# A change to a kernel

A Trainium2 kernel in raw Bass. Each change is traced through the code before it is run; then its result is given, and at the end why.

## The inputs

From the reference program:

~~~python
kernel_name = 'mk_metaformer_d2_conv_nhwc128_3f5a04'
~~~

The reference program's inputs, by name, type and shape:

~~~text
x: float32 [32, 56, 56, 128]
L0_conv_rpb_table: float32 [169, 4]
L0_conv_w_qkv: float32 [384, 128]
L0_conv_w_proj: float32 [128, 128]
L0_conv_b_proj: float32 [128]
L0_ffn_router_w: float32 [128, 8]
L0_ffn_router_b: float32 [8]
L0_ffn_expert_w: float32 [8, 128, 128]
L0_ffn_expert_b: float32 [8, 128]
L1_conv_Wf: float32 [128, 260]
L1_conv_bf: float32 [260]
L1_conv_k0: float32 [3, 3, 1, 128]
L1_conv_k1: float32 [5, 5, 1, 128]
L1_conv_k2: float32 [7, 7, 1, 128]
L1_conv_Wh: float32 [128, 128]
L1_conv_bh: float32 [128]
L1_conv_gamma: float32 [128]
L1_conv_beta: float32 [128]
L1_conv_Wp: float32 [128, 128]
L1_conv_bp: float32 [128]
L1_ffn_W: float32 [128, 128]
L1_ffn_V: float32 [128, 128]
L1_ffn_gamma: float32 [128]
L1_ffn_beta: float32 [128]
~~~

## The kernel

This version passes the check below. Parts that the changes do not touch are left out, as marked.

~~~python
from contextlib import ExitStack
import concourse.bass as bass
from concourse import mybir
F32 = mybir.dt.float32
ALU = mybir.AluOpType
ACT = mybir.ActivationFunctionType
AX = mybir.AxisListType
P = 128
C = 128
IMG = 56
PIX = IMG * IMG
WS = 7
SHIFT = 3
WTOK = WS * WS
HEADS = 4
# ... lines 16 to 18 left out
BANK = 512
MANY = 1 << 20
class Step:
    def __init__(self, loop, unroll, off):
        self.loop, self.unroll, self.off = loop, unroll, off
        self.is_static = isinstance(loop, int)
    def __add__(self, k):
        return Step(self.loop, self.unroll, self.off + k)
    def __sub__(self, k):
        return self + -k
    def val(self, scale=1, plus=0):
        return self.loop * (self.unroll * scale) + (self.off * scale + plus)
    def slot(self, n):
        assert self.unroll % n == 0
        return self.off % n
    def turn(self, n, scale=1, plus=0):
        return self.loop * (self.unroll // n * scale) + (self.off // n * scale + plus)
# ... lines 36 to 48 left out
def hold(eng, sem, value, ticks):
    eng.wait_ge(sem, value)
    eng.sem_inc(ticks, 1)
class Stage:
    def __init__(self, nc, name):
        self.nc, self.name, self.ctx, self.used = nc, name, ExitStack(), []
    def sb(self, name, shape):
        return self.ctx.enter_context(self.nc.sbuf_tensor(f"{self.name}_{name}", shape, F32))
    def ps(self, name, shape):
        return self.ctx.enter_context(self.nc.psum_tensor(f"{self.name}_{name}", shape, F32))
    def sem(self, name):
        self.used.append(self.ctx.enter_context(self.nc.semaphore(f"{self.name}_{name}")))
        return self.used[-1]
    def sems(self, name, n):
        return [self.sem(f"{name}{i}") for i in range(n)]
    def clear(self):
        with self.nc.Block() as block:
            @block.gpsimd
            def _(pool):
# ... lines 68 to 72 left out
def dram(ap, offset, dims):
    return bass.AP(ap.tensor, offset, [list(d) for d in dims])
def row_to_all(ap, n, offset=0):
    return dram(ap, offset, [(0, P), (1, n)])
def attention_stage(nc, B, x_win, w_qkv_t, w_proj_t, b_proj, rpb_rev, shift_mask, ident, x1):
    N = B * 8
    PAIRS, W = 4, 8
    SCALE = float(HD) ** -0.5
    EPS = 1e-6
    U = 8
    S = Stage(nc, "att")
    with S.ctx:
# ... lines 85 to 97 left out
        xnT = S.sb("xnT", [C, W * WTOK])
# ... lines 99 to 114 left out
        ticks = S.sem("ticks")
# ... lines 116 to 147 left out
        def _(sp):
# ... lines 149 to 151 left out
            SIDE = 2 * WS - 1
            for h in range(HEADS):
                for r1 in range(WS):
                    off = h * SIDE * SIDE + (WS - 1 - r1) * SIDE + WS - 1
                    sp.dma_start(dram(rel_dram, (h * WTOK + r1 * WS) * WTOK, [(WS, WS), (WTOK, WS), (1, WS)]),
                                 dram(rpb_rev, off, [(SIDE, WS), (-1, WS), (1, WS)])).then_inc(rel_spread, 16)
            sp.wait_ge(rel_spread, 16 * HEADS * WS)
            sp.wait_ge(rel_zero, 1)
            for base in (0, 64):
                sp.dma_start(relb[base:base + WTOK, :, :],
                             dram(rel_dram, 0, [(WTOK, WTOK), (WTOK * WTOK, HEADS), (1, WTOK)])).then_inc(rel_in, 16)
# ... lines 163 to 168 left out
            def step(n, first, last):
# ... lines 170 to 177 left out
                for odd in range(2):
                    for part in range(2):
                        at = part * IMG * 28 * C + n.off % 8 * WTOK * 4 * C + odd * C
# ... lines 181 to 189 left out
        def _(pool):
# ... lines 191 to 197 left out
            def norm(n):
# ... lines 199 to 204 left out
                pool.sem_inc(ticks, 1)
# ... lines 206 to 212 left out
            def step(n, first, last):
# ... lines 214 to 216 left out
                if last < -2:
                    if first >= 2:
                        pool.wait_ge(xT_out, n.val(1, -1))
                        pool.sem_inc(ticks, 1)
# ... lines 221 to 223 left out
        def _(act):
# ... lines 225 to 230 left out
            def qk(n):
                act.wait_ge(f1_full, n.val(2, 1))
                act.activation(qT[:], pf[:, 1, 0:W * WTOK], ACT.Copy, scale=SCALE).then_inc(q_out, 1)
# ... lines 234 to 238 left out
            def probs_by_key(n):
                for half in range(2):
                    act.wait_ge(turned[half], n.val(1, 1))
                    copy(prT[:, half, :, :].rearrange("t q i -> t (q i)"), pb[:, half, :]).then_inc(prT_out[half], 1)
# ... lines 243 to 270 left out
        def _(dve):
# ... lines 272 to 283 left out
            def layer_stats(n):
                a, s = n.slot(4), n.slot(8)
                dve.wait_ge(x_in[s], n.turn(8, 32, 32))
# ... lines 287 to 320 left out
            def step(n, first, last):
# ... lines 322 to 326 left out
                if last < -3:
                    if first >= 1:
                        dve.wait_ge(normed, n.val())
                        dve.sem_inc(ticks, 1)
# ... lines 331 to 338 left out
        def _(pe):
# ... lines 340 to 342 left out
            def turn(n, first):
                pe.wait_ge(normed, n.val(1, 1))
                if first >= 1:
                    pe.wait_ge(k_out, n.val())
                for t in range(PAIRS):
                    ins = pe.transpose(pf[:, 0, t * P:(t + 1) * P], xn[:, n.slot(4), t, :], idn[:])
                ins.then_inc(f0_full, 1)
            def qk(n, first):
# ... lines 351 to 353 left out
                pe.matmul(pf[:, 1, 0:W * WTOK], wqkv[:, 0:C], xnT[:], start=True, stop=True).then_inc(f1_full, 1)
                pe.matmul(pf[:, 0, 0:W * WTOK], wqkv[:, C:2 * C], xnT[:], start=True, stop=True).then_inc(f0_full, 1)
# ... lines 356 to 375 left out
            def turn_probs(n, first):
# ... lines 377 to 379 left out
                for half in range(2):
                    if half == 1 and first >= 1:
                        hold(pe, x1_ready, n.val(), ticks)
                    for pair in range(PAIRS):
                        at = pair * HEADS + 2 * half
                        ins = pe.transpose(pb[:, half, pair * P:(pair + 1) * P],
                                           pr[:, at:at + 2, :].rearrange("p h j -> p (h j)"), idn[:])
                    ins.then_inc(turned[half], 1)
            def attend(n):
# ... lines 389 to 391 left out
                for w in range(W):
                    pair, i0 = w // 2, (w % 2) * 64
# ... lines 394 to 429 left out
def expert_stage(nc, B, x1, router_w, router_b, expert_w, expert_b, erank, ident, x2, kernels, gvec_dram, group_dram, rows_dram):
# ... lines 431 to 434 left out
    E = EXPERTS
# ... lines 436 to 439 left out
    U = 4
    S = Stage(nc, "moe")
    with S.ctx:
# ... lines 443 to 455 left out
        xnT = S.sb("xnT", [C, 2, T, P])
# ... lines 457 to 459 left out
        one = S.sb("one", [P, 2, T, E])
        best = S.sb("best", [P, 2, T])
        top = S.sb("top", [P, 2, T])
        gap = S.sb("gap", [P, T])
        share = S.sb("share", [P, 2, T])
        part = S.sb("part", [P, 2, T, E])
# ... lines 466 to 475 left out
        ticks = S.sem("ticks")
# ... lines 477 to 498 left out
        def _(sp):
            for dst, src in ((idn[:], ident), (wr[:], router_w), (wr_last[:], row_to_all(router_w, E, (C - 1) * E)),
                             (we[:], dram(expert_w, 0, [(C, C), (C * C, E), (1, C)])),
                             (we_last[:], dram(expert_w, (C - 1) * C, [(0, C), (C * C, E), (1, C)])), (rank[:], erank)):
                sp.dma_start(dst, src).then_inc(const_in, 16)
            sp.wait_ge(centred, 2)
            sp.dma_start(wr[C - 1:C, :], dram(router_b, 0, [(E, 1), (1, E)])).then_inc(const_in, 16)
            sp.dma_start(we[C - 1:C, :, :], dram(expert_b, 0, [(E * C, 1), (C, E), (1, C)])).then_inc(const_in, 16)
# ... lines 507 to 509 left out
            def taps(first, last):
# ... lines 511 to 516 left out
                if first == 3:
                    sp.wait_ge(gvec_out, 16)
                    sp.dma_start(dram(group_dram, 0, [(G_ALL, 2 * QUAD), (1, G_ALL)]),
                                 dram(gvec_dram, 0, [(G_ALL, 2 * QUAD), (1, G_ALL)])).then_inc(group_in, 16)
# ... lines 521 to 540 left out
        def _(pool):
# ... lines 542 to 545 left out
            def scale(n, first):
# ... lines 547 to 587 left out
        def _(act):
            def front(n, first):
                if first >= 1:
                    act.wait_ge(expert_done[0], n.val(T, -T))
                    act.sem_inc(ticks, 1)
                for b, (t0, t1) in enumerate(HALVES):
                    act.wait_ge(turned[b], n.val(1, 1))
                    act.activation(xnT[:, n.slot(2), t0:t1, :], px[:, b, 0:(t1 - t0) * P], ACT.Copy).then_inc(xT_out[b], 1)
# ... lines 596 to 602 left out
            def shares(n):
                act.wait_ge(routing, n.val(ROUTE_OPS, GAP_READY))
                act.activation(share[:, 0, :], gap[:], ACT.Sigmoid, scale=-1.0)
                act.activation(share[:, 1, :], gap[:], ACT.Sigmoid).then_inc(shares_ready, 1)
            def pick(n, t, first):
                b = (n.off * T + t) % 2
                if first >= 1 or t >= 2:
                    act.wait_ge(paired_ready, n.val(T, t - 1))
                    act.sem_inc(ticks, 1)
# ... lines 612 to 636 left out
        def _(dve):
# ... lines 638 to 658 left out
            def wide(x):
# ... lines 660 to 767 left out
        def _(pe):
            pe.wait_ge(const_in, CONSTS + BIASES)
            def turn(n, first):
                hold(pe, normed_act, n.val(1, 1), ticks)
                pe.wait_ge(normed, n.val(TP, TP))
                for b, (t0, t1) in enumerate(HALVES):
                    if first >= 1:
                        pe.wait_ge(xT_out[b], n.val())
                    for t in range(t0, t1):
                        ins = pe.transpose(px[:, b, (t - t0) * P:(t - t0 + 1) * P], xn[:, n.slot(2), t, :], idn[:])
                    ins.then_inc(turned[b], 1)
# ... lines 779 to 785 left out
            def experts(n, t, first):
                b = (n.off * T + t) % 2
                for half in (1, 0):
# ... lines 789 to 793 left out
                    pe.matmul(pe_out[:, b, half, :], xnT[:, n.slot(2), t, :],
                              we[:, half * 4:half * 4 + 4, :].rearrange("d e c -> d (e c)"), start=True, stop=True)\
                        .then_inc(expert_done[half], 1)
            def step(n, first, last):
                if first == 0:
                    turn(n, 0)
                    logits(n, 0)
                for t in range(T):
                    experts(n, t, first)
                    if last < -1:
                        if t == 0:
                            turn(n + 1, 1)
                        if t == 1:
                            logits(n + 1, 1)
            run_steps(pe, N, U, step, 4)
# ... lines 809 to 815 stand in the diff
G_LEN = tuple(P - 1 + P * b for b in BLOCKS)
G_OFF = (0, G_LEN[0], G_LEN[0] + G_LEN[1])
G_ALL = sum(G_LEN)
TILES = 28
GRP = 4
PART = 2 * IMG
def load_quads(eng, dst, src, n, sem):
    for half in range(2):
        for row, real, rows in ((0, SHIFT, 48), (48, SHIFT + 48, 5), (IMG - SHIFT, 0, SHIFT)):
            p0 = half * IMG + real
            eng.dma_start(dst[p0:p0 + rows, :, :].rearrange("p k c -> p (k c)"),
                          dram(src, n.val(PIX * C, (half * IMG + row) * TILES * C), [(TILES * C, rows), (1, TILES * C)]))\
               .then_inc(sem, 16)
def quad_columns(g):
    at = g + SHIFT
# ... lines 831 to 833 left out
def focal_input_stage(nc, B, x2, Wf, bf, ident, q, c0, gates):
    EPS = 1e-6
    OUT = 2 * C + 4
    NG = TILES // GRP
    N = B * NG
    U = 2 * NG
# ... lines 840 to 842 left out
    S = Stage(nc, "foc")
    with S.ctx:
        idn = S.sb("idn", [P, P])
        wf = S.sb("wf", [C, OUT])
        wlast = S.sb("wlast", [C, OUT])
# ... lines 848 to 850 left out
        mv = S.sb("mv", [PART, 7, GRP, 2])
        rstd = S.sb("rstd", [PART, 7, GRP])
        nmean = S.sb("nmean", [PART, 7, GRP])
# ... lines 854 to 861 stand in the diff
        ticks = S.sem("ticks")
        const_in, centred, filled = S.sem("const_in"), S.sem("centred"), S.sem("filled")
        x_in = S.sems("x_in", 2)
# ... lines 865 to 868 left out
        c_made, c_read, g_read = S.sem("c_made"), S.sem("c_read"), S.sem("g_read")
        q_out, c_out, g_out = S.sems("q_out", 2), S.sems("c_out", 2), S.sems("g_out", 2)
        block = S.block()
# ... lines 872 to 879 stand in the diff
                sp.dma_start(dst, src).then_inc(const_in, 16)
            sp.wait_ge(centred, 1)
            sp.dma_start(wf[C - 1:C, :], dram(bf, 0, [(OUT, 1), (1, OUT)])).then_inc(const_in, 16)
# ... lines 883 to 886 left out
            def step(n, first, last):
                m, c = image(n)
                s = m.slot(2)
                if first == 0:
                    for k in range(2):
                        load_quads(sp, xin[:, k, :, :], x2, m + k, x_in[k])
                    load_freed(m + 2, n.val(1, NG))
                if c == NG - 3 and last < -2 * NG - 3:
                    load_freed(m + 3, n.val(1, NG + 3))
                if c < NG - 1:
# ... lines 897 to 914 stand in the diff
            pool.memset(halfneg[:], -0.5).then_inc(filled, 1)
            pool.memset(xn[:], 1.0).then_inc(filled, 1)
            pool.memset(xnT[:], 0.0).then_inc(filled, 1)
            pool.wait_ge(filled, 3)
            def scale(n):
# ... lines 920 to 946 left out
        def _(act):
            act.wait_ge(filled, 3)
            def norm(n, first):
# ... lines 950 to 954 left out
                for t in range(HERE, GRP):
                    ins = act.activation(xn[:, n.slot(2), t, 0:C - 1], xin[:, m.slot(2), GRP * c + t, 0:C - 1], ACT.Identity,
                                         bias=nmean[:, a, t:t + 1], scale=rstd[:, a, t:t + 1])
                ins.then_inc(normed_act, 1)
            def query(n, first):
                m, c = image(n)
                if c == 0 and first >= 2 * NG:
                    hold(act, q_out[m.slot(2)], m.turn(2, 16), ticks)
                hold(act, q_made, n.val(1, 1), ticks)
                at = c * ROWS8 * IMG
                act.activation(qs[:, m.slot(2), at:at + ROWS8 * IMG], pq[:, n.slot(2), 0:ROWS8 * IMG], ACT.Copy).then_inc(q_read, 1)
            def context(n, first):
                m, c = image(n)
# ... lines 968 to 980 stand in the diff
                        norm(n + k, k)
                query(n, first)
                if last < -9:
                    norm(n + 9, first + 9)
                context(n, first)
            run_steps(act, N, U, step, AHEAD)
        @block.vector
        def _(dve):
            dve.wait_ge(const_in, CONSTS)
            dve.tensor_tensor(wf[:], wf[:], wlast[:], ALU.subtract).then_inc(centred, 1)
# ... lines 991 to 1012 left out
                dve.scalar_tensor_tensor(out=nmean[:, a, :], in0=mv[:, a, :, 0], scalar=-1.0, in1=rstd[:, a, :],
                                         op0=ALU.mult, op1=ALU.mult).then_inc(nmean_done, 1)
            def spread(n, first):
# ... lines 1016 to 1022 stand in the diff
                for h0, hn, k0, kn, at in quad_columns(c):
                    at += h0 * EVEN + k0 * WS
                    last_col = at + (hn - 1) * EVEN + (kn - 1) * WS
                    to = xnT[:, s, 1:1 + IMG, at:last_col + 1:WS] if last_col > at else xnT[:, s, 1:1 + IMG, at:at + 1]
                    ins = dve.tensor_copy(to.rearrange("p r (h k) -> p h k r", h=hn), rows[:, h0:h0 + hn, k0:k0 + kn, :])
# ... lines 1028 to 1048 left out
        def _(pe):
            pe.wait_ge(const_in, CONSTS + BIASES)
            def turn(n, first):
                hold(pe, normed, n.val(1, 1), ticks)
                hold(pe, normed_act, n.val(1, 1), ticks)
                if first >= 2:
                    hold(pe, xT_out, n.val(1, -1), ticks)
                for t in range(GRP):
                    ins = pe.transpose(px[:, n.slot(2), t * PART:(t + 1) * PART], xn[:, n.slot(2), t, :], idn[0:PART, 0:PART])
                ins.then_inc(turned, 1)
            def query(n, first):
                m, c = image(n)
                if c == 0:
                    hold(pe, xT_out, m.val(NG, NG), ticks)
                if first >= 2:
                    hold(pe, q_read, n.val(1, -1), ticks)
                pe.matmul(pq[:, n.slot(2), 0:ROWS8 * IMG].rearrange("p (r w) -> p r w", w=IMG), wf[:, 0:C],
# ... lines 1066 to 1080 stand in the diff
                        turn(n + k, k)
                query(n, first)
                context(n, first)
                if last < -8:
                    turn(n + 8, first + 8)
            run_steps(pe, N, U, step, AHEAD)
T_ALL = P * sum(BLOCKS)
T_OFF = (0, P * BLOCKS[0], P * (BLOCKS[0] + BLOCKS[1]))
def load_taps(eng, gvec, kernels, sem):
    for k, size in enumerate(TAPS):
        r = size // 2
        at = G_OFF[k] + P - 1 + FURTHEST[k] - r * ROW - r
        for row in range(size):
            eng.dma_start(gvec[:, at + row * ROW:at + row * ROW + size],
                          dram(kernels[k], row * size, [(size * size, C), (1, size)])).then_inc(sem, 16)
def expand_taps(eng, group_dram, rows_dram, s, sem):
    for k, blocks in enumerate(BLOCKS):
        eng.dma_start(dram(rows_dram, s * QUAD * P * T_ALL + T_OFF[k], [(P * T_ALL, QUAD), (T_ALL, P), (1, P * blocks)]),
                      dram(group_dram, s * QUAD * G_ALL + G_OFF[k] + P - 1,
                           [(G_ALL, QUAD), (-1, P), (1, P * blocks)])).then_inc(sem, 16)
def convolution_stage(nc, B, c0, gates, gap_mask, ctx_all, gvec_dram, group_dram, rows_dram):
    N = C
    HALF = B // 2
    U = 8
    PER = QUAD
    AHEAD = 4
    S = Stage(nc, "conv")
    with S.ctx:
        ones = S.sb("ones", [P, P])
# ... lines 1110 to 1116 stand in the diff
        g1 = S.sb("g1", [P, B, EVEN])
        g2 = S.sb("g2", [P, B, EVEN])
        g3 = S.sb("g3", [P, B, EVEN])
        pooled = S.sb("pooled", [P, B])
        glob = S.sb("glob", [P, B])
        out = S.sb("out", [P, 2, B, PER, EVEN])
        pc = [S.ps(f"pc{k}", [P, 2, BANK]) for k in range(3)]
        pm = S.ps("pm", [P, BANK])
        ticks = S.sem("ticks")
        zeroed = S.sem("zeroed")
        const_in = S.sem("const_in")
# ... lines 1128 to 1133 stand in the diff
        summed, gglob, summed_glob = S.sem("summed"), S.sem("gglob"), S.sem("summed_glob")
        combined = S.sem("combined")
# ... lines 1136 to 1141 stand in the diff
            sp.dma_start(gap[:], gap_mask).then_inc(const_in, 16)
            def make_rows(g):
                s = g.slot(2)
                sp.dma_start(dram(group_dram, s * PER * G_ALL, [(G_ALL, PER), (1, G_ALL)]),
                             dram(gvec_dram, g.val(PER * G_ALL), [(G_ALL, PER), (1, G_ALL)])).then_inc(group_in[s], 16)
                hold(sp, group_in[s], g.turn(2, 16), ticks)
                expand_taps(sp, group_dram, rows_dram, s, rows_made[s])
# ... lines 1149 to 1155 stand in the diff
                sp.dma_start(toep[:, s, :, :], dram(rows_dram, s * PER * P * T_ALL, [(T_ALL, P), (P * T_ALL, PER), (1, T_ALL)]))\
                  .then_inc(toep_in[s], 16)
            def step(n, first, last):
                if n.off % PER != PER - 1:
                    return
                g = Step(n.loop, U // PER, n.off // PER)
                if first < PER:
                    load(g, 0)
                    load(g + 1, 1)
                if last + 1 < -2 * PER + 1:
                    hold(sp, toep_in[g.slot(2)], g.turn(2, 16, 16), ticks)
# ... lines 1167 to 1173 left out
            for s in range(2):
                sp.wait_ge(stored[s], 16 * (NG // 2))
        @block.gpsimd
        def _(pool):
            pool.memset(ones[:], 1.0).then_inc(zeroed, 1)
            pool.wait_ge(const_in, 32)
            def step(n, first, last):
                pool.wait_ge(activated[1], n.val(1, 1))
                if first >= 1:
                    pool.sem_inc(ticks, 1)
                    pool.wait_ge(combined, n.val())
                pool.tensor_tensor(g2[:], c2[:, n.slot(2), :, :], gate[:, 1, :, :], ALU.mult).then_inc(gated2, 1)
            run_steps(pool, N, U, step, AHEAD)
        @block.scalar
# ... lines 1188 to 1218 stand in the diff
                    act.sem_inc(ticks, 1)
                    act.wait_ge(gglob, n.val())
# ... lines 1221 to 1237 stand in the diff
            dve.wait_ge(const_in, 32)
            def products(n, first):
                s = n.slot(2)
                dve.wait_ge(activated[2], n.val(1, 1))
                dve.tensor_reduce(pooled[:], c3[:, s, :, :], AX.X, ALU.add).then_inc(pooled_part, 1)
                if first >= 1:
                    dve.wait_ge(combined, n.val())
                dve.tensor_tensor(g3[:], c3[:, s, :, :], gate[:, 2, :, :], ALU.mult).then_inc(gated3, 1)
                dve.wait_ge(gated3, n.val(1, 1))
                dve.sem_inc(ticks, 1)
                dve.wait_ge(gated1, n.val(1, 1))
                dve.tensor_tensor(g3[:], g3[:], g1[:], ALU.add).then_inc(summed, 1)
            def first_gate(n, first):
                dve.wait_ge(activated[0], n.val(1, 1))
                if first >= 1:
                    dve.sem_inc(ticks, 1)
                    dve.wait_ge(summed_glob, n.val())
                dve.tensor_tensor(g1[:], c1[:, n.slot(4), :, :], gate[:, 0, :, :], ALU.mult).then_inc(gated1, 1)
            def combine(n, first):
# ... lines 1257 to 1259 left out
                dve.sem_inc(ticks, 1)
# ... lines 1261 to 1266 left out
                if first >= 2 * PER and n.off % PER == 0:
                    dve.sem_inc(ticks, 1)
                    dve.wait_ge(stored[s], g.turn(2, 16))
                dve.sem_inc(ticks, 1)
                dve.wait_ge(gated2, n.val(1, 1))
                dve.tensor_tensor(out[:, s, :, n.off % PER, :], g3[:], g2[:], ALU.add).then_inc(combined, 1)
# ... lines 1273 to 1276 left out
                    first_gate(n, first)
                    products(n, first)
            run_steps(dve, N + 1, U, step, AHEAD)
# ... lines 1280 to 1308 stand in the diff
                    pe.wait_ge(glob_ready, n.val())
                    pe.sem_inc(ticks, 1)
# ... lines 1311 to 1328 stand in the diff
    EPS, EPS_T = 1e-3, 1e-5
    NG = TILES // GRP
    ROWS8 = IMG // NG
    COLS8 = ROWS8 * IMG
    N = B * NG
    U = 2 * NG
    AHEAD = 14
    PIECES = 17
    S = Stage(nc, "mod")
    with S.ctx:
# ... lines 1339 to 1351 left out
        cin = S.sb("cin", [TOK, 2, C, EVEN])
# ... lines 1353 to 1370 left out
        ticks = S.sem("ticks")
# ... lines 1372 to 1386 left out
        def _(sp):
            for dst, src in ((idn[:], ident), (wh[:], Wh), (wp[:], Wp), (bpr[:], row_to_all(bp, C)),
                             (gcol[:], dram(gamma, 0, [(1, C), (1, 1)])), (bcol[:], dram(beta, 0, [(1, C), (1, 1)])),
                             (hcol[:], dram(bh, 0, [(1, C), (1, 1)]))):
                sp.dma_start(dst, src).then_inc(const_in, 16)
            def load_cq(m):
# ... lines 1393 to 1399 left out
                sp.dma_start(qT[:, s, :], dram(q, m.val(PIX), [(B * PIX, C), (1, PIX)])).then_inc(q_in[s], 16)
            def store(n):
                m, c = image(n)
                s = m.slot(2)
                for h0, hn, k0, kn, at in quad_columns(c):
                    for h in range(h0, h0 + hn):
                        col = at + h * EVEN + k0 * WS
                        sp.dma_start(dram(x3, m.val(PIX * C, col * C), [(IMG * C, IMG), (WS * C, kn), (1, C)]),
                                     xin[h * IMG:(h + 1) * IMG, s, GRP * c + k0:GRP * c + k0 + kn, :]).then_inc(x3_out[s], 16)
# ... lines 1409 to 1431 left out
        def _(pool):
# ... lines 1433 to 1440 left out
            def add_bias(n):
                m, c = image(n)
                if c == 0:
                    pool.wait_ge(x_in[m.slot(2)], m.turn(2, 16 * 6, 16 * 6))
# ... lines 1445 to 1464 left out
        def _(act):
            act.wait_ge(const_in, CONSTS)
            act.wait_ge(filled, 6)
            def context_out(n, first):
# ... lines 1469 to 1471 left out
                act.activation(cT[:, n.slot(2), :], pt[:, 0:COLS8], ACT.Copy).then_inc(cT_out, 1)
            def square(n):
                m, c = image(n)
                rows = slice(c * ROWS8, (c + 1) * ROWS8)
                hold(act, gated, n.val(1, 1), ticks)
                act.activation(sq[:, m.slot(2), :, :, rows], yT[:, m.slot(2), :, :, rows], ACT.Square).then_inc(squared, 1)
# ... lines 1478 to 1504 left out
            act.activation(gout[:], pg[:, 0:C + 1], ACT.Copy).then_inc(gram_copied, 1)
        @block.vector
        def _(dve):
# ... lines 1508 to 1514 left out
            def gate(n, first):
# ... lines 1516 to 1523 left out
                rows = slice(c * ROWS8, (c + 1) * ROWS8)
# ... lines 1525 to 1603 left out
        def _(pe):
# ... lines 1605 to 1665 left out
def recurrent_stage(nc, B, x3, gram, W, w_t, v_t, gamma, beta, ident, out):
# ... lines 1667 to 1669 left out
    SUB = 4
    TT = TC // SUB
    ROWS = TT * B
    EPS, EPS_T = 1e-5, 1e-5
    COUNT = float(B * PIX)
    U = 4
    S = Stage(nc, "rec")
    with S.ctx:
# ... lines 1678 to 1708 left out
        ticks = S.sem("ticks")
# ... lines 1710 to 1720 left out
        def column(t):
            at = (t % SUB) * ROWS + (t // SUB) * B
            return slice(at, at + B)
        @block.sync
        def _(sp):
            for dst, src in ((idn[:], ident), (wnat[:], W), (wt[:], w_t), (vt[:], v_t), (gr[:], gram),
                             (gcol[:], dram(gamma, 0, [(1, C), (1, 1)])), (bcol[:], dram(beta, 0, [(1, C), (1, 1)]))):
                sp.dma_start(dst, src).then_inc(const_in, 16)
            def move(tensor, n, tile, part, sem):
# ... lines 1730 to 1750 left out
        def _(pool):
# ... lines 1752 to 1781 left out
        def _(act):
            def step(n, first, last):
                a = n.slot(2)
                for t in range(TC):
                    cs = column(t)
                    if t == 0 and first >= 2:
                        act.wait_ge(y_turned, n.val(1, -1))
                        act.sem_inc(ticks, 1)
                    act.wait_ge(added, n.val(TC, t + 1))
                    act.activation(yT[:, a, cs], ph[:, a, cs], ACT.Sigmoid).then_inc(moved, 1)
            run_steps(act, N, U, step)
        @block.vector
        def _(dve):
# ... lines 1795 to 1819 left out
            def layer_stats(n):
                a, s = n.slot(2), n.slot(4)
                dve.wait_ge(x_in[s], n.turn(4, 16 * TT, 16 * TT))
# ... lines 1823 to 1831 left out
            def finish(n, first):
                if first >= 2:
                    dve.wait_ge(stored[n.slot(2)], n.turn(2, 16 * TT))
                    dve.sem_inc(ticks, 1)
# ... lines 1836 to 1856 left out
        def _(pe):
# ... lines 1858 to 1874 left out
            def drive(n, piece):
                if piece == 0:
                    pe.wait_ge(xT_out, n.val(1, 1))
                cs = slice(piece * ROWS, (piece + 1) * ROWS)
# ... lines 1879 to 1890 left out
            def add(n, cs, before):
                for r in range(0, C, 32):
                    ins = pe.matmul(ph[r:r + 32, n.slot(2), cs], vt[:, r:r + 32], before, start=False, stop=True,
                                    skip_group_check=True)
                ins.then_inc(added, 1)
            def step(n, first, last):
# ... lines 1897 to 1902 left out
                for t in range(TC):
                    cs = column(t)
# ... lines 1905 to 1925 left out
            run_steps(pe, N, U // 2, step)
def metaformer_program(nc, B, a):
    def scratch(name, *shape):
        return nc.dram_tensor(name, shape, F32).ap()
    x1 = scratch("x1", B * PIX, C)
# ... lines 1931 to 1937 stand in the diff
    taps = scratch("gvec_dram", C, G_ALL), scratch("group_dram", 2, QUAD, G_ALL), scratch("rows_dram", 2, QUAD, P, T_ALL)
    attention_stage(nc, B, a["x_windows"], a["w_qkv_t"], a["w_proj_t"], a["b_proj"], a["rpb_rev"],
                    a["shift_mask"], a["ident"], x1)
    expert_stage(nc, B, x1, a["router_w"], a["router_b"], a["expert_w"], a["expert_b"], a["erank"], a["ident"], x2,
                 [a["k0"], a["k1"], a["k2"]], *taps)
    focal_input_stage(nc, B, x2, a["Wf"], a["bf"], a["ident"], q, c0, gates)
    convolution_stage(nc, B, c0, gates, a["gap_mask"], ctx_all, *taps)
# ... lines 1945 to 1948 left out
def _shape_constants(np):
    tok = np.arange(WTOK)
    row, col = tok // WS, tok % WS
    shift = np.zeros((P, 2, 4, WTOK), np.float32)
    for last_band in range(2):
        for w in range(8):
            part = (row >= WS - SHIFT) * last_band * 2 + (col >= WS - SHIFT) * (w == 7)
# ... lines 1956 to 1973 left out
    B = x.shape[0]
# ... lines 1975 to 2010 left out
~~~

## The check

Each version is built for the chip and then run in the instruction-level simulator with its race detector on. The run must end, and the outputs must be finite and agree with the reference within bounds. A version can fail by a data race, a semaphore race, a deadlock, NaN or inf, wrong values, a read of memory that it has not written, or a refusal by the build. The simulator fills memory that was never written with NaN and refuses most reads of bytes that still belong to an earlier tile. The race detector takes semaphore waits and drains, with what follows from them, as order. Queue order serves between TensorE's matmuls and transposes, except in the row-tile case below; on another engine it does not order a compute instruction's write after an earlier compute instruction's read, whatever the distance. It also counts as data races, when nothing orders them, two engines on one PSUM bank and 32-partition quadrant, reads included; two matmuls from different row tiles of one tiling mode into one bank and quadrant; and two Pool instructions in which different Q7 cores both read or both write the same 16 partitions, the cores being counted from each operand's start partition. A wait on an engine's compute instruction covers its earlier compute instructions. Most reads of SBUF or PSUM bytes last written under another tensor's name are refused, padding included.

## Change 1, to the kernel above

~~~diff
--- before.py
+++ after.py
@@ -809,7 +809,6 @@
 ROW = 64
 QUAD = 4
 GROUPS = C // QUAD
-ODD = IMG // 2 + 1
 EVEN = IMG // 2
 BLOCKS = (2, 3, 4)
 FURTHEST = (64, 128, 192)
@@ -854,8 +853,8 @@
         xn = S.sb("xn", [PART, 2, GRP, C])
         xnT = S.sb("xnT", [C, 2, IMG + 2, ROW])
         qs = S.sb("qs", [C, 2, PIX])
-        cs = S.sb("cs", [P, 2, C, ODD])
-        gs = S.sb("gs", [P, 2, 4, ODD])
+        cs = S.sb("cs", [P, 2, C, EVEN])
+        gs = S.sb("gs", [P, 2, 4, EVEN])
         px = S.ps("px", [P, 2, BANK])
         pq = S.ps("pq", [P, 2, BANK])
         py = S.ps("py", [P, 2, GRP, BANK // 2])
@@ -872,8 +871,6 @@
         CONSTS, BIASES = 16 * 3, 16
         def image(n):
             return Step(n.loop, 2, n.off // NG), n.off % NG
-        def pair_groups(c):
-            return [(c, GRP * c, GRP)] + ([(NG, GRP * NG, 1)] if c == NG - 1 else [])
         @block.sync
         def _(sp):
             for dst, src in ((idn[:], ident), (wf[:], Wf), (wlast[:], row_to_all(Wf, OUT, (C - 1) * OUT))):
@@ -897,18 +894,17 @@
                     return
                 hold(sp, q_read, n.val(1, 1), ticks)
                 sp.dma_start(dram(q, m.val(PIX), [(B * PIX, C), (1, PIX)]), qs[:, s, :]).then_inc(q_out[s], 16)
-                hold(sp, c_read, m.val(NG + 1, NG + 1), ticks)
-                sp.dma_start(dram(c0, m.val(C * ODD), [(B * C * ODD, P), (1, C * ODD)]),
+                hold(sp, c_read, n.val(1, 1), ticks)
+                sp.dma_start(dram(c0, m.val(C * EVEN), [(B * C * EVEN, P), (1, C * EVEN)]),
                              cs[:, s, :, :].rearrange("p c j -> p (c j)")).then_inc(c_out[s], 16)
-                hold(sp, g_read, m.val(NG + 1, NG + 1), ticks)
-                for half, j0 in ((0, 0), (1, 1)):
-                    sp.dma_start(dram(gates, m.val(EVEN, half * ROW * 4 * B * EVEN), [(4 * B * EVEN, ROW), (B * EVEN, 4), (1, EVEN)]),
-                                 gs[(1 - half) * ROW:(2 - half) * ROW, s, :, j0:j0 + EVEN]).then_inc(g_out[s], 16)
+                hold(sp, g_read, n.val(1, 1), ticks)
+                sp.dma_start(dram(gates, m.val(EVEN), [(4 * B * EVEN, P), (B * EVEN, 4), (1, EVEN)]),
+                             gs[:, s, :, :]).then_inc(g_out[s], 16)
             run_steps(sp, N, U, step, 4 * NG)
             for s in range(2):
                 images = (B + 1 - s) // 2
                 sp.wait_ge(c_out[s], 16 * images)
-                sp.wait_ge(g_out[s], 32 * images)
+                sp.wait_ge(g_out[s], 16 * images)
                 sp.wait_ge(q_out[s], 16 * images)
         @block.gpsimd
         def _(pool):
@@ -968,13 +964,13 @@
                 s = m.slot(2)
                 if c == 0 and first >= 2 * NG:
                     hold(act, c_out[s], m.turn(2, 16), ticks)
-                    hold(act, g_out[s], m.turn(2, 32), ticks)
-                for i, j, jn in pair_groups(c):
-                    hold(act, c_made, m.val(NG + 1, i + 1), ticks)
-                    act.activation(cs[:, s, :, j:j + jn].rearrange("p c j -> p j c"), py[:, i % 2, 0:jn, 0:C], ACT.Copy)\
-                       .then_inc(c_read, 1)
-                    act.activation(gs[:, s, :, j:j + jn].rearrange("p l j -> p j l"), py[:, i % 2, 0:jn, C:C + 4], ACT.Copy)\
-                       .then_inc(g_read, 1)
+                    hold(act, g_out[s], m.turn(2, 16), ticks)
+                hold(act, c_made, n.val(1, 1), ticks)
+                j = GRP * c
+                act.activation(cs[:, s, :, j:j + GRP].rearrange("p c j -> p j c"), py[:, n.slot(2), :, 0:C], ACT.Copy)\
+                   .then_inc(c_read, 1)
+                act.activation(gs[:, s, :, j:j + GRP].rearrange("p l j -> p j l"), py[:, n.slot(2), :, C:C + 4], ACT.Copy)\
+                   .then_inc(g_read, 1)
             def step(n, first, last):
                 if first == 0:
                     for k in range(9):
@@ -1016,7 +1012,7 @@
                 m, c = image(n)
                 s = m.slot(2)
                 if c == 0 and first >= 2 * NG:
-                    hold(dve, c_made, m.val(NG + 1, -NG - 1), ticks)
+                    hold(dve, c_made, m.val(NG, -NG), ticks)
                     hold(dve, q_made, m.val(NG, -NG), ticks)
                 hold(dve, turned, n.val(1, 1), ticks)
                 rows = px[:, n.slot(2), 0:GRP * PART].rearrange("p (k h r) -> p h k r", k=GRP, h=2)
@@ -1066,15 +1062,14 @@
                           xnT[:, m.slot(2), 1 + c * ROWS8:1 + (c + 1) * ROWS8, 0:IMG], start=True, stop=True).then_inc(q_made, 1)
             def context(n, first):
                 m, c = image(n)
-                for i, j0, jn in pair_groups(c):
-                    if first >= 2 or i >= 2:
-                        hold(pe, c_read, m.val(NG + 1, i - 1), ticks)
-                        hold(pe, g_read, m.val(NG + 1, i - 1), ticks)
-                    for j in range(jn):
-                        r = 2 * (j0 + j)
-                        ins = pe.matmul(py[:, i % 2, j, 0:C + 4], xnT[:, m.slot(2), r:r + 2, :].rearrange("p r w -> p (r w)"),
-                                        wf[:, C:OUT], start=True, stop=True)
-                    ins.then_inc(c_made, 1)
+                if first >= 2:
+                    hold(pe, c_read, n.val(1, -1), ticks)
+                    hold(pe, g_read, n.val(1, -1), ticks)
+                for j in range(GRP):
+                    r = 1 + 2 * (GRP * c + j)
+                    ins = pe.matmul(py[:, n.slot(2), j, 0:C + 4], xnT[:, m.slot(2), r:r + 2, :].rearrange("p r w -> p (r w)"),
+                                    wf[:, C:OUT], start=True, stop=True)
+                ins.then_inc(c_made, 1)
             def step(n, first, last):
                 if first == 0:
                     for k in range(8):
@@ -1110,7 +1105,7 @@
         gap = S.sb("gap", [P, 1])
         gate = S.sb("gate", [P, 4, B, EVEN])
         toep = S.sb("toep", [P, 2, PER, T_ALL])
-        cin = S.sb("cin", [P, 2, B, PER, ODD])
+        cin = S.sb("cin", [P, 2, B, PER, EVEN])
         c1 = S.sb("c1", [P, 4, B, EVEN])
         c2 = S.sb("c2", [P, 2, B, EVEN])
         c3 = S.sb("c3", [P, 2, B, EVEN])
@@ -1128,6 +1123,7 @@
         rows_made = S.sems("rows_made", 2)
         group_in, toep_in, c0_in = S.sems("group_in", 2), S.sems("toep_in", 2), S.sems("c0_in", 2)
         convolved = S.sems("convolved", 3)
+        corners_made = S.sem("corners_made")
         activated = S.sems("activated", 3)
         gated1, gated2, gated3 = S.sem("gated1"), S.sem("gated2"), S.sem("gated3")
         pooled_part, averaged, glob_ready = S.sem("pooled_part"), S.sem("averaged"), S.sem("glob_ready")
@@ -1136,6 +1132,10 @@
         stored = S.sems("stored", 2)
         block = S.block()
         NG = N // PER
+        def images(half):
+            return slice(half * HALF, (half + 1) * HALF)
+        def image_pairs(bank, half):
+            return bank[:, half, 0:HALF * EVEN].rearrange("p (b i) -> p b i", i=EVEN)
         @block.sync
         def _(sp):
             sp.dma_start(gate[:], gates).then_inc(const_in, 16)
@@ -1149,7 +1149,7 @@
             def load(g, first):
                 s = g.slot(2)
                 sp.dma_start(cin[:, s, :, :, :].rearrange("p b c j -> p b (c j)"),
-                             dram(c0, g.val(PER * ODD), [(B * C * ODD, P), (C * ODD, B), (1, PER * ODD)]))\
+                             dram(c0, g.val(PER * EVEN), [(B * C * EVEN, P), (C * EVEN, B), (1, PER * EVEN)]))\
                   .then_inc(c0_in[s], 16)
                 if first >= 2:
                     hold(sp, rows_made[s], g.turn(2, 48), ticks)
@@ -1188,31 +1188,40 @@
         def _(act):
             act.wait_ge(zeroed, 1)
             act.wait_ge(const_in, 32)
-            def gelu(k, n, first):
-                dst, slots = (c1, c2, c3)[k], (4, 2, 2)[k]
-                act.wait_ge(convolved[k], n.val(1, 1))
-                if first >= slots:
+            def gelu1(n, first):
+                act.wait_ge(convolved[0], n.val(1, 1))
+                if first >= 4:
                     act.sem_inc(ticks, 1)
-                    act.wait_ge((gated1, gated2, gated3)[k], n.val(1, 1 - slots))
-                    if k < 2:
-                        act.sem_inc(ticks, 1)
-                        act.wait_ge(convolved[k + 1], n.val(1, 1 - slots))
-                    else:
-                        act.sem_inc(ticks, 1)
-                        act.wait_ge(pooled_part, n.val(1, -1))
+                    act.wait_ge(gated1, n.val(1, -3))
+                    act.sem_inc(ticks, 1)
+                    act.wait_ge(convolved[1], n.val(1, -3))
                 for half in range(2):
-                    b = slice(half * HALF, (half + 1) * HALF)
-                    if k < 2:
-                        ins = act.activation(dst[:, n.slot(slots), b, :],
-                                             pc[k][:, half, 0:HALF * EVEN].rearrange("p (b i) -> p b i", i=EVEN),
-                                             ACT.Gelu, scale=gap[:])
-                        continue
-                    pairs = pc[k][:, half, 0:HALF * ODD].rearrange("p (b i) -> p b i", i=ODD)
-                    for row in range(2):
-                        at, to = (1 - row) * ROW, row * ROW
-                        ins = act.activation(dst[to:to + ROW, n.slot(slots), b, :], pairs[at:at + ROW, :, row:row + EVEN],
-                                             ACT.Gelu, scale=gap[at:at + ROW, :])
-                ins.then_inc(activated[k], 1)
+                    ins = act.activation(c1[:, n.slot(4), images(half), :], image_pairs(pc[0], half), ACT.Gelu, scale=gap[:])
+                ins.then_inc(activated[0], 1)
+            def gelu2(n, first):
+                act.wait_ge(convolved[1], n.val(1, 1))
+                if first >= 2:
+                    act.sem_inc(ticks, 1)
+                    act.wait_ge(gated2, n.val(1, -1))
+                    act.sem_inc(ticks, 1)
+                    act.wait_ge(convolved[2], n.val(1, -1))
+                for half in range(2):
+                    ins = act.activation(c2[:, n.slot(2), images(half), :], image_pairs(pc[1], half), ACT.Gelu, scale=gap[:])
+                ins.then_inc(activated[1], 1)
+            def gelu3_plain(n, first):
+                act.wait_ge(convolved[2], n.val(1, 1))
+                if first >= 2:
+                    act.sem_inc(ticks, 1)
+                    act.wait_ge(gated3, n.val(1, -1))
+                    act.sem_inc(ticks, 1)
+                    act.wait_ge(pooled_part, n.val(1, -1))
+                act.activation(c3[:, n.slot(2), images(0), :], image_pairs(pc[2], 0), ACT.Gelu, scale=gap[:])
+            def gelu3_swapped(n):
+                for row in range(2):
+                    at, to = (1 - row) * ROW, row * ROW
+                    ins = act.activation(c3[to:to + ROW, n.slot(2), images(1), :], image_pairs(pc[2], 1)[at:at + ROW],
+                                         ACT.Gelu, scale=gap[at:at + ROW, :])
+                ins.then_inc(activated[2], 1)
             def average(n, first):
                 act.wait_ge(averaged, n.val(1, 1))
                 if first >= 1:
@@ -1221,17 +1230,19 @@
                 act.activation(glob[:], pm[:, 0:B], ACT.Gelu, scale=1.0 / PIX).then_inc(glob_ready, 1)
             def step(n, first, last):
                 if first == 0:
-                    gelu(0, n, 0)
-                    gelu(0, n + 1, 1)
-                    gelu(1, n, 0)
+                    gelu1(n, 0)
+                    gelu1(n + 1, 1)
+                    gelu2(n, 0)
                 if last < -3:
-                    gelu(0, n + 2, first + 2)
-                if last < -2:
-                    gelu(1, n + 1, first + 1)
+                    gelu1(n + 2, first + 2)
                 if first >= 1:
                     average(n - 1, first - 1)
                 if last < -1:
-                    gelu(2, n, first)
+                    gelu3_plain(n, first)
+                if last < -2:
+                    gelu2(n + 1, first + 1)
+                if last < -1:
+                    gelu3_swapped(n)
             run_steps(act, N + 1, U, step, AHEAD)
         @block.vector
         def _(dve):
@@ -1280,29 +1291,57 @@
         @block.tensor
         def _(pe):
             pe.wait_ge(zeroed, 1)
-            def convolve(k, n, first, group_first):
+            LOW, HIGH, ALL = (0, ROW), (ROW, P), (0, P)
+            def block_of(k, n, half, away, rows=ALL, outs=ALL, start=False):
                 g = Step(n.loop, U // PER, n.off // PER)
-                ch, s = n.off % PER, g.slot(2)
-                if k == 0 and ch == 0:
+                s, ch = g.slot(2), n.off % PER
+                tile = (cin[:, s, :, ch, :], c1[:, n.slot(4), :, :], c2[:, n.slot(2), :, :])[k]
+                at = T_OFF[k] + FURTHEST[k] - P * away
+                (r0, r1), (m0, m1) = rows, outs
+                i0, i1 = max(0, -away), min(EVEN, EVEN - away)
+                w = toep[r0:r1, s, ch, at + m0:at + m1]
+                if k == 2 and half == 1:
+                    m0, m1 = ROW - m0, ROW - m0 + ROW
+                return pe.matmul(image_pairs(pc[k], half)[m0:m1, :, i0:i1], w,
+                                 tile[r0:r1, images(half), i0 + away:i1 + away], start=start, stop=(rows != ALL), skip_group_check=True)
+            def ready(k, n, first):
+                g = Step(n.loop, U // PER, n.off // PER)
+                s = g.slot(2)
+                if k == 0 and n.off % PER == 0:
                     hold(pe, c0_in[s], g.turn(2, 16, 16), ticks)
                     hold(pe, toep_in[s], g.turn(2, 16, 16), ticks)
                 if k > 0:
                     hold(pe, activated[k - 1], n.val(1, 1), ticks)
                 if first >= 1:
                     pe.wait_ge(activated[k], n.val())
-                blocks, wide = BLOCKS[k], (EVEN, EVEN, ODD)[k]
-                had = (ODD, EVEN, EVEN)[k]
-                tile = (cin[:, s, :, ch, :], c1[:, n.slot(4), :, :], c2[:, n.slot(2), :, :])[k]
-                order = [blocks // 2] + [i for i in range(blocks) if i != blocks // 2]
-                for blk in order:
-                    w = toep[:, s, ch, T_OFF[k] + blk * P:T_OFF[k] + (blk + 1) * P]
-                    away = blocks - 1 - blk - (0, 1, 2)[k]
-                    i0, i1 = max(0, -away), min(wide, had - away)
-                    for half in range(2):
-                        b = slice(half * HALF, (half + 1) * HALF)
-                        ins = pe.matmul(pc[k][:, half, 0:HALF * wide].rearrange("p (b i) -> p b i", i=wide)[:, :, i0:i1],
-                                        w, tile[:, b, i0 + away:i1 + away],
-                                        start=(blk == order[0]), stop=(blk == order[-1]), skip_group_check=True)
+            def centre(k, n, first):
+                ready(k, n, first)
+                for half in range(2):
+                    block_of(k, n, half, 0, start=True)
+            def middle_plain(n, first):
+                ready(2, n, first)
+                for away in (0, 1, -1):
+                    block_of(2, n, 0, away, start=(away == 0))
+            def middle_swapped(n):
+                for away in (0, 1, -1):
+                    for outs in (LOW, HIGH):
+                        block_of(2, n, 1, away, outs=outs, start=(away == 0))
+            def four(crossed, straight):
+                (k, n, half, far), (j, m, part, low, high) = crossed, straight
+                block_of(k, n, half, -far, HIGH, LOW)
+                block_of(j, m, part, low, LOW, HIGH if j == 2 else LOW)
+                second = block_of(j, m, part, high, HIGH, LOW if j == 2 else HIGH)
+                first = block_of(k, n, half, far, LOW, HIGH)
+                return first, second
+            def whole(k, n, first):
+                centre(k, n, first)
+                for half in range(2):
+                    if k == 0:
+                        block_of(0, n, half, -1, HIGH, LOW)
+                        ins = block_of(0, n, half, 1, LOW, HIGH)
+                    else:
+                        for away in (-1, 1):
+                            ins = block_of(1, n, half, away)
                 ins.then_inc(convolved[k], 1)
             def average(n, first):
                 if first >= 1:
@@ -1311,18 +1350,43 @@
                 pe.wait_ge(pooled_part, n.val(1, 1))
                 pe.matmul(pm[:, 0:B], ones[:], pooled[:], start=True, stop=True).then_inc(averaged, 1)
             def step(n, first, last):
-                if first == 0:
-                    convolve(0, n, 0, 0)
-                    convolve(0, n + 1, 1, 0)
-                    convolve(1, n, 0, 0)
-                if last < -3:
-                    convolve(0, n + 2, first + 2, 0)
-                if last < -2:
-                    convolve(1, n + 1, first + 1, 0)
+                has1, has2, has3 = last < -3, last < -2, last < -1
+                if first == 0:
+                    whole(0, n, 0)
+                    whole(0, n + 1, 1)
+                    whole(1, n, 0)
+                if has1:
+                    centre(0, n + 2, first + 2)
+                if has2:
+                    centre(1, n + 1, first + 1)
+                if has1:
+                    four((0, n + 2, 0, 1), (1, n + 1, 0, -1, 1))
+                    made1, made2 = four((0, n + 2, 1, 1), (1, n + 1, 1, -1, 1))
+                    made1.then_inc(convolved[0], 1)
+                    made2.then_inc(corners_made, 1)
+                elif has2:
+                    for half in range(2):
+                        block_of(1, n + 1, half, -1, LOW, LOW)
+                        made2 = block_of(1, n + 1, half, 1, HIGH, HIGH)
+                    made2.then_inc(corners_made, 1)
+                if has3:
+                    middle_plain(n, first)
                 if first >= 1:
                     average(n - 1, first - 1)
-                if last < -1:
-                    convolve(2, n, first, 0)
+                if has3:
+                    middle_swapped(n)
+                if has2:
+                    hold(pe, corners_made, n.val(2, 1), ticks)
+                    made2, _ = four((1, n + 1, 0, 1), (1, n + 1, 1, 1, -1))
+                    made2.then_inc(corners_made, 1)
+                    made3, _ = four((2, n, 0, 2), (2, n, 1, 2, -2))
+                    made3.then_inc(convolved[2], 1)
+                    hold(pe, corners_made, n.val(2, 2), ticks)
+                    made2, _ = four((1, n + 1, 1, 1), (1, n + 1, 0, 1, -1))
+                    made2.then_inc(convolved[1], 1)
+                elif has3:
+                    made3, _ = four((2, n, 0, 2), (2, n, 1, 2, -2))
+                    made3.then_inc(convolved[2], 1)
             run_steps(pe, N + 1, U, step, AHEAD)
 def focal_output_stage(nc, B, ctx_all, q, x2, Wh, bh, gamma, beta, Wp, bp, ident, x3, gram):
     TOK = PART
@@ -1931,7 +1995,7 @@
     x2 = scratch("x2", B * PIX, C)
     x3 = scratch("x3", B * PIX, C)
     q = scratch("q", C, B * PIX)
-    c0 = scratch("c0", P, B, C, ODD)
+    c0 = scratch("c0", P, B, C, EVEN)
     gates = scratch("gates", P, 4, B, EVEN)
     ctx_all = scratch("ctx_all", GROUPS, P, B, QUAD, EVEN)
     gram = scratch("gram", C, C + 1)
~~~

### Trace

1. The hunks in diff order.
 - `ODD` is deleted.
 - Focal stage: `cs` and `gs` shrink to `EVEN`; `pair_groups` is deleted; the SP stores of `c0` and `gates` get new counts; ACT `context`, the DVE wait and PE `context` are rewritten.
 - Convolution stage: `cin` shrinks; semaphore `corners_made` is added, with helpers `images` and `image_pairs`; the `cin` load uses `EVEN`.
 - ACT `gelu` splits into `gelu1`, `gelu2`, `gelu3_plain` and `gelu3_swapped`, in a new order.
 - PE `convolve` becomes full blocks and 64-row or 64-column pieces (`block_of`, `centre`, `middle_plain`, `middle_swapped`, `four`, `whole`).
 - DRAM `c0` shrinks.

2. Focal geometry. PE reads `xnT` rows `r = 1 + 2 * (GRP * c + j)`. For c=0 these are rows 1..8, and for c=6 the last j reads rows 55 and 56. `xnT` has 58 rows and the image lies in 1..56. `query` at c=0 holds `xT_out` at (m+1)*7, so the whole image is written. Columns 56..63 come from `pool.memset(xnT[:], 0.0)`. Every pair is aligned to an even image row. `gs[:, s, :, :]` is [128,4,28], matching the destination dims (P,4,EVEN). The old half swap existed only for the shifted pairs, so the direct store is right.

3. Focal counts. There is one `c_made`, `c_read` and `g_read` per n. Context n waits for n-1, so context n-2 in the same `py` slot has been read; `n.slot(2)` is legal with U=14. At c=6 SP waits `n.val(1, 1)` = 7(m+1), all groups of the image. The DVE wait `m.val(NG, -NG)` = 7(m-1) covers image m-2, the last user of that `xnT` slot. `g_out` gains 16 per image, and both the reuse wait and the final wait say 16. For images 0, 1 and 2 the wait at image 2 is 16, met by image 0. These close.

4. Do the smaller pieces stay within `toep`, with `BLOCKS` still (2,3,4)? `at = T_OFF[k] + FURTHEST[k] - P * away`.
 - k=0 (256 columns): away 0 uses 64..192; away -1 with outs LOW uses 192..256; away 1 with outs HIGH uses -64+64=0..64.
 - k=1 (384): away -1 is 256..384, away 1 is 0..128.
 - k=2 (512): away 0 is 192..320, ±1 are 64..192 and 320..448, -2 LOW is 448..512, 2 HIGH is 0..64.
 All are in range. For k=1 the column equals the old `blk * P` with away = 1-blk, so the sign agrees.

5. Are needed blocks dropped? With pair-aligned rows, away -1 gives dy = r-2-m, where r and m are the row parities of input and output.
 - Reach 1 needs only HIGH→LOW for away -1 and LOW→HIGH for +1, which `crossed` gives.
 - Reach 2 needs HIGH→LOW, LOW→LOW and HIGH→HIGH for -1. The first `four` gives LOW→LOW at -1 and HIGH→HIGH at 1; the later one gives LOW→LOW at 1 and HIGH→HIGH at -1; crossed gives the rest. LOW→HIGH at -1 is dy=-3, outside reach.
 - Reach 3 needs all of ±1 (`middle_plain`, `middle_swapped`) and only crossed ±2.
 Omitted weights with column wrap have a padding column as input or as output: as input it is zero in `cin` by step 2, and in `c1` and `c2` it depends on `gap`; as output it is masked by `gap` in the gelu. The mask contents of `gap` are not printed but it serves the same role before.

6. The swap. For k=2, half 1, `m0, m1 = ROW - m0, ROW - m0 + ROW` comes after `w`: LOW goes to partitions 64..127 and HIGH to 0..63. `gelu3_swapped` reads `[at:at + ROW]` with at=(1-row)*64 and writes row*64, which undoes it. No `ALL` output reaches half 1 of k=2.

7. Row tiles in one bank and quadrant. In the first `four`, the crossed bank is `pc[0]` half 0: HIGH→partitions 0..63, LOW→64..127. The straight bank is `pc[1]` half 0: LOW→0..63, HIGH→64..127. Each bank's two tiles use different quadrants. In the k=2 `four`, half 1 has physical LOW→LOW and HIGH→HIGH, half 0 is crossed.
 Could `pc[1]` be hit by both row tiles? Half 0: straight in phase one, crossed in the third `four`, straight in the last. Half 1: straight, straight, crossed. Before the third stands `hold(pe, corners_made, n.val(2, 1), ticks)`; its increment is on `second` of the half 1 `four`, later than all straight work of half 0. Before the last stands the wait for 2n+2, on `first`, the final instruction of the third `four`. At n=0 the values are 1 and 2; at n=60, 121 and 122; at n=126 the `elif has2` branch gives 253 and the next 254. The next channel's tiles follow `ready`, which waits for `activated[1]`, after the previous conversion. Closed.

8. Accumulation bits. The Trainium skill's PSUM page says `first_mm` clears a bank for the written quadrants only. `centre` starts with away 0 over all 28 pairs and 128 outputs. `middle_swapped` starts LOW and HIGH once each in different quadrants, then adds. Later pieces have start=False and add everywhere. `stop` is false on full-row pieces, leaving `whole(1)` without a stop; the same page says `last_mm` has no observable effect, and `skip_group_check=True` is set.

9. Order and deadlock. PE step n waits `activated[0] >= n+2`, `activated[1] >= n+1`, `activated[2] >= n`; ACT step n-1 supplies the last of each. ACT step n takes `gelu1(n+2)` (PE `made1`), `average(n-1)`, `gelu3_plain(n)` (PE `made3`), `gelu2(n+1)` (PE's last `four`), then `gelu3_swapped(n)`. PE emits in that same order: `made1`, averaged, `made3`, `made2`. `average(n-1)` needs `pooled_part >= n`, from DVE after `activated[2] >= n`, emitted in ACT step n-1. `gelu2(n+1)` needs `gated2 >= n`, from Pool step n-1, which needs `combined >= n-1` and `activated[1] >= n`. No cycle appears. At n=127 only conv 3 runs through `elif has3`; at n=128 only the average.

10. Buffer reuse. `gelu1(n+4)` waits `convolved[1] >= n+1`, posted on the final matmul reading `c1` for channel n. `gelu2(n+2)` waits `convolved[2] >= n+1`, posted after all of PE's `c2` reads, and `gated2 >= n+1` for Pool's read. `gelu3_swapped` has no wait of its own, but `gelu3_plain` earlier on ACT waited for all of `pc[2]` and for both `c3` readers. PE rewrites `pc[2]` only after `activated[2]`, incremented on the last swapped read. SP's waits before reloading `cin` and `toep` are partly left out; counts of `convolved` keep one per channel, and each is on the last matmul of its layer.

11. Operands. Matmuls start at partitions 0 or 64 with 64 or 128 rows; stationary and moving use the same `r0:r1`. `scale=gap[at:at + ROW, :]` matches the input's partitions. Space shrinks; no PSUM is added.

12. Forecast: a pass. The riskiest access is crossed `pc[1]` writes onto quadrants the other row tile wrote; the two `corners_made` holds order them. Residual doubt lies in the hidden reload waits and the builder's view of tiled fp32 matmuls.

Verdict before the run: it passes the check (chance of passing: 83 in 100).

### Result

The version passed the check. It also gave the right result on a Trainium2 chip.

## Why change 1 passed

A near version failed with a data race:

~~~text
PsumBankConflict: PSUM bank conflict (core 0): PE WRITE(conv_pc1) and the earlier PE WRITE(conv_pc1) both use PSUM bank 2, partitions 0-31, and nothing orders them: the earlier instruction is PE instruction #30264 and engine PE is only synchronized with PE instructions through #30258. PSUM collision: two Tensor Engine matmuls from different row tiles (stationary operands at SBUF partitions 0 and 64, tiling mode 64x64) write the same PSUM bank quadrant (partitions 0-63 and 0-63) without ordering. The PE array runs different row tiles of one tiling mode concurrently; on trn2 this is NRT error 1004 (PSUM_COLLISION) at 4 or more fp32 columns per matmul and silently wrong sums at 1-2 columns.
[cut]
~~~

From that version to this one:

~~~diff
--- before.py
+++ after.py
@@ -1124,4 +1124,5 @@
         group_in, toep_in, c0_in = S.sems("group_in", 2), S.sems("toep_in", 2), S.sems("c0_in", 2)
         convolved = S.sems("convolved", 3)
+        corners_made = S.sem("corners_made")
         activated = S.sems("activated", 3)
         gated1, gated2, gated3 = S.sem("gated1"), S.sem("gated2"), S.sem("gated3")
@@ -1361,10 +1362,12 @@
                 if has1:
                     four((0, n + 2, 0, 1), (1, n + 1, 0, -1, 1))
-                    made1, _ = four((0, n + 2, 1, 1), (1, n + 1, 1, -1, 1))
+                    made1, made2 = four((0, n + 2, 1, 1), (1, n + 1, 1, -1, 1))
                     made1.then_inc(convolved[0], 1)
+                    made2.then_inc(corners_made, 1)
                 elif has2:
                     for half in range(2):
                         block_of(1, n + 1, half, -1, LOW, LOW)
-                        block_of(1, n + 1, half, 1, HIGH, HIGH)
+                        made2 = block_of(1, n + 1, half, 1, HIGH, HIGH)
+                    made2.then_inc(corners_made, 1)
                 if has3:
                     middle_plain(n, first)
@@ -1374,7 +1377,10 @@
                     middle_swapped(n)
                 if has2:
-                    four((1, n + 1, 0, 1), (1, n + 1, 1, 1, -1))
-                    _, made3 = four((2, n, 0, 2), (2, n, 1, 2, -2))
+                    hold(pe, corners_made, n.val(2, 1), ticks)
+                    made2, _ = four((1, n + 1, 0, 1), (1, n + 1, 1, 1, -1))
+                    made2.then_inc(corners_made, 1)
+                    made3, _ = four((2, n, 0, 2), (2, n, 1, 2, -2))
                     made3.then_inc(convolved[2], 1)
+                    hold(pe, corners_made, n.val(2, 2), ticks)
                     made2, _ = four((1, n + 1, 1, 1), (1, n + 1, 0, 1, -1))
                     made2.then_inc(convolved[1], 1)
~~~

The weakest place is `pc[1]`. In half 0, the first `four` writes straight pieces (rows LOW to partitions 0..63), the third writes crossed pieces (rows HIGH to partitions 0..63), and the last writes straight ones again. Two row tiles therefore meet in one bank and quadrant.

The deciding rule stands in the message and the Trainium skill's PSUM page, which agree: different row tiles of one tiling mode may not write one bank and quadrant at once, and queue order does not prevent it. `hold(pe, corners_made, n.val(2, 1), ticks)` puts the first straight pieces before the crossed ones. `hold(pe, corners_made, n.val(2, 2), ticks)` does the same before the last `four`, where half 0 turns straight and half 1 crossed.

The near version lacks both holds and the increments. Its message names two `conv_pc1` writes from stationary partitions 0 and 64 into partitions 0-63. The pair is likely the first straight LOW piece of half 0 and the crossed HIGH piece of the third `four`: #30264 is six after #30258, which fits two `centre` calls of two matmuls, then the second matmul of `four`, if only matmuls are numbered.

The near version also took `made3` from `second`, so `convolved[2]` could rise before the final crossed piece. The passing version takes `first`; that fault alone was not run.

The trace in hindsight. The forecast was right. Step 7 decided it: it listed the straight and crossed phases of both halves of `pc[1]`, and closed them with the two `corners_made` holds, whose values 1 and 2, 121 and 122, 253 and 254 recount correctly. Step 10 left SP's reload waits open, and step 5 rested on the unprinted contents of `gap`; the pass settles both for the simulated run, and the chip result agrees. Step 12's doubt about tiled fp32 matmuls is settled by the build and the chip run. Step 8's reading that a missing stop does no harm is borne out by right values on both.

To carry over. When a convolution is split into row tiles that add into one PSUM bank, list for each bank and quadrant which row tile writes it in each phase, and require a semaphore wait that covers the earlier tile's last matmul, or an explicit drain, wherever the row tile changes within one tiling mode. Check too that each completion increment sits on the matmul issued last.
